# First version of a two-layer cross-attention kernel in raw Bass: five hand-synchronised engine programs that overlap the early half of one batch with the late half of the one before

A Trainium2 kernel in raw Bass, reviewed for correctness before it was run.

## The reference

~~~python
import numpy as np
import jax
import jax.numpy as jnp
def _softmax(x, axis=-1):
    return jax.nn.softmax(x, axis=axis)
def _gelu(x):
    return jax.nn.gelu(x, approximate=True)
def _silu(x):
    return jax.nn.silu(x)
def _sigmoid(x):
    return jax.nn.sigmoid(x)
def _layernorm(x, axis=-1, eps=1e-05):
    m = jnp.mean(x, axis=axis, keepdims=True)
    v = jnp.var(x, axis=axis, keepdims=True)
    return (x - m) / jnp.sqrt(v + eps)
def _scatter_add(tgt, idx, src, axis=0):
    return tgt.at[idx].add(src)
def _segment_sum(src, seg, n):
    return jax.ops.segment_sum(src, seg, n)
kernel_name = 'mk_xattn_seq_d2_seqx_r2_1d3305'
def setup_inputs(seed: int=0):
    np.random.seed(seed)
    _w = jnp.asarray
    def _rec_inputs():
        import jax
        import jax.numpy as jnp
        _rk = jax.random.key(seed)
        x = -0.0003929 + 0.9999 * jax.random.normal(jax.random.fold_in(_rk, 1), (16, 512, 512), jnp.float32)
        _lenS = 512 - jax.random.randint(jax.random.fold_in(_rk, 7), (16,), 0, max(1, 512 // 4) + 1, jnp.int32)
        _lenS2 = 120 - jax.random.randint(jax.random.fold_in(_rk, 8), (16,), 0, max(1, 120 // 4) + 1, jnp.int32)
        _ctx_1024P = jax.random.normal(jax.random.fold_in(_rk, 11), (16, 16, 512), jnp.float32)
        _ctx_1024c = jax.random.dirichlet(jax.random.fold_in(_rk, 511), 0.3 * jnp.ones((16,), jnp.float32), (16, 120))
        _ctx_1024t = jnp.einsum('bsk,bkd->bsd', _ctx_1024c, _ctx_1024P)
        _ctx_1024t = _ctx_1024t * jax.lax.rsqrt(jnp.mean(jnp.square(_ctx_1024t)) + 1e-12) * 0.953939
        ctx_1024 = 2.81802e-05 + 1.00001 * (_ctx_1024t + 0.3 * jax.random.normal(jax.random.fold_in(_rk, 611), (16, 120, 512), jnp.float32))
        return (x, ctx_1024)
    x, ctx_1024 = _rec_inputs()
    def _L0_xattn_setup():
        import jax, jax.numpy as jnp
        import numpy as np
        B, L, D = (32, 256, 512)
        H, DK, DV = (8, 16, 16)
        def _xavier(key, shape):
            fan_in, fan_out = (shape[0], shape[1])
            std = (2.0 / (fan_in + fan_out)) ** 0.5
            return std * jax.random.normal(key, shape, dtype=jnp.float32)
        key = jax.random.key(seed)
        ks = jax.random.split(key, 11)
        return {'Q': jax.random.normal(ks[0], (B, L, D), jnp.float32), 'K': jax.random.normal(ks[1], (B, L, D), jnp.float32), 'V': jax.random.normal(ks[2], (B, L, D), jnp.float32), 'W_q': _xavier(ks[3], (D, H * DK)), 'W_k': _xavier(ks[4], (D, H * DK)), 'W_v': _xavier(ks[5], (D, H * DV)), 'W_o': _xavier(ks[6], (H * DV, D)), 'w1': _xavier(ks[7], (D, D)), 'b1': jnp.zeros((D,), jnp.float32), 'w2': _xavier(ks[8], (D, D)), 'b2': jnp.zeros((D,), jnp.float32)}
    _L0_xattn_all = _L0_xattn_setup()
    _L0_xattn_in = {k: v for k, v in _L0_xattn_all.items() if k in ('W_q', 'W_k', 'W_v', 'W_o', 'w1', 'b1', 'w2', 'b2')}
    del _L0_xattn_all
    def _L1_xattn_setup():
        import jax, jax.numpy as jnp
        import numpy as np
        B, SR, SF, D = (8, 1024, 1024, 512)
        key = jax.random.key(seed)
        k1, k2 = jax.random.split(key)
        H_real = jax.random.normal(k1, (B, SR, D), dtype=jnp.float32)
        H_fake = jax.random.normal(k2, (B, SF, D), dtype=jnp.float32)
        return {'H_real': H_real, 'H_fake': H_fake}
    _L1_xattn_all = _L1_xattn_setup()
    _L1_xattn_in = {k: v for k, v in _L1_xattn_all.items() if k in ()}
    del _L1_xattn_all
    return {'x': x, 'ctx_1024': ctx_1024, 'L0_xattn_W_q': _L0_xattn_in['W_q'], 'L0_xattn_W_k': _L0_xattn_in['W_k'], 'L0_xattn_W_v': _L0_xattn_in['W_v'], 'L0_xattn_W_o': _L0_xattn_in['W_o'], 'L0_xattn_w1': _L0_xattn_in['w1'], 'L0_xattn_b1': _L0_xattn_in['b1'], 'L0_xattn_w2': _L0_xattn_in['w2'], 'L0_xattn_b2': _L0_xattn_in['b2']}
def reference(x, ctx_1024, L0_xattn_W_q, L0_xattn_W_k, L0_xattn_W_v, L0_xattn_W_o, L0_xattn_w1, L0_xattn_b1, L0_xattn_w2, L0_xattn_b2):
    import jax
    import jax.numpy as jnp
    def _L0_xattn_ref(Q, K, V, W_q, W_k, W_v, W_o, w1, b1, w2, b2):
        import jax, jax.numpy as jnp
        import numpy as np
        B, L, D = (32, 256, 512)
        H, DK, DV = (8, 16, 16)
        def _xavier(key, shape):
            fan_in, fan_out = (shape[0], shape[1])
            std = (2.0 / (fan_in + fan_out)) ** 0.5
            return std * jax.random.normal(key, shape, dtype=jnp.float32)
        b, lq, _ = Q.shape
        lk = K.shape[1]
        Qh = (Q @ W_q).reshape(b, lq, H, DK)
        Kh = (K @ W_k).reshape(b, lk, H, DK)
        Vh = (V @ W_v).reshape(b, lk, H, DV)
        scale = 1.0 / jnp.sqrt(jnp.float32(DK))
        scores = jnp.einsum('bqhd,bkhd->bhqk', Qh, Kh) * scale
        attn = jax.nn.softmax(scores, axis=-1)
        ctx = jnp.einsum('bhqk,bkhd->bqhd', attn, Vh).reshape(b, lq, H * DV)
        attn_out = ctx @ W_o
        X = Q + attn_out
        h = jax.nn.relu(X @ w1.T + b1)
        ffn_out = h @ w2.T + b2
        return ffn_out + X
    def _L1_xattn_ref(H_real, H_fake):
        import jax, jax.numpy as jnp
        import numpy as np
        B, SR, SF, D = (8, 1024, 1024, 512)
        scores = jnp.einsum('brd,bfd->brf', H_real, H_fake)
        weights = jax.nn.softmax(scores, axis=-1)
        context = jnp.einsum('brf,bfd->brd', weights, H_fake)
        return H_real + context
    x = _L0_xattn_ref(x, ctx_1024, ctx_1024, L0_xattn_W_q, L0_xattn_W_k, L0_xattn_W_v, L0_xattn_W_o, L0_xattn_w1, L0_xattn_b1, L0_xattn_w2, L0_xattn_b2)
    x = _L1_xattn_ref(x, ctx_1024)
    return x
_drawn_inputs = setup_inputs
def setup_inputs(seed=0):
    import zlib
    import numpy as np
    out = dict(_drawn_inputs(seed))
    spreads = {'L0_xattn_b1': (0.0, 0.1), 'L0_xattn_b2': (0.0, 0.1)}
    factors = {}
    for name, (base, spread) in spreads.items():
        noise = np.random.default_rng([zlib.crc32(name.encode()), seed]).standard_normal(out[name].shape)
        drawn = base * np.exp(spread * noise) if base else spread * noise
        out[name] = jnp.asarray(drawn.astype(out[name].dtype))
    for name, factor in factors.items():
        out[name] = (out[name] * factor).astype(out[name].dtype)
    return out
~~~

## The kernel

A first version; none has passed the check yet.

The kernel computes multi-head cross-attention, output projection, residual and feed-forward, then a second single-head attention over the same context, in a transposed layout with the model dimension on partitions. Each step runs the first attention of batch `a = b + 1` beside the feed-forward and second attention of batch `b`, with every dependency carried by counting semaphores. Head maxima come from a cheap fp32r ranking matmul. They are transposed and fed back as extra contraction rows, so that one fp32 matmul yields shifted scores with keys on partitions. Values and softmax sums accumulate in 32-column tiles, two heads per tile.

~~~python
import concourse.bass as bass
from concourse import mybir
from concourse.alu_op_type import AluOpType
from contextlib import ExitStack
BATCHES, QUERIES, DIM, KEYS = 16, 512, 512, 120
HEADS, HEAD_DIM = 8, 16
PART = 128
CHUNKS = DIM // PART
TILES = QUERIES // PART
PROJ = HEADS * HEAD_DIM
HALF = HEADS // 2
SCALE = HEAD_DIM ** -0.5
LOW_HEADS = 6
LOW_ROWS = LOW_HEADS * HEAD_DIM
MAX_COLS = LOW_ROWS + HEADS
HEAD_ORDER = [0, 2, 4, 6, 1, 3, 5, 7]
def cross_attention_ffn_attention(nc, xT_d, ctx_d, ctxT_d, wq_d, wk_d, wv_d, wo_d, w1T_d, b1_d, w2T_d, b2_d,
                                  ident_d, head_rows_d, shift_rows_d, outT_d):
    fp32, fp32r = mybir.dt.float32, mybir.dt.float32r
    ACT, AX = mybir.ActivationFunctionType, mybir.AxisListType
    ADD, MULT = AluOpType.add, AluOpType.mult
    with ExitStack() as ctx:
        def sb(name, shape, dt=fp32):
            return ctx.enter_context(nc.sbuf_tensor(name, shape, dt))
        def bank(name):
            return ctx.enter_context(nc.psum_tensor(name, [PART, 512], fp32))
        def sem(name):
            return ctx.enter_context(nc.semaphore(name))
        wq = sb("wq", [PART, CHUNKS, PROJ])
        wk = sb("wk", [PART, CHUNKS, PROJ])
        wv = sb("wv", [PART, CHUNKS, PROJ])
        wo = sb("wo", [PROJ, DIM])
        w1T = sb("w1T", [PART, CHUNKS, DIM])
        w2T = sb("w2T", [PART, CHUNKS, DIM])
        b1 = sb("b1", [PART, CHUNKS])
        b2 = sb("b2", [PART, CHUNKS])
        ident = sb("ident", [PART, PART])
        head_rows = sb("head_rows", [PART, HEADS])
        shift_rows = sb("shift_rows", [PART, HEADS])
        ones_cols = sb("ones_cols", [KEYS, 2, 32])
        xT = [sb(f"xT{p}", [PART, CHUNKS, QUERIES]) for p in range(2)]
        keysT = [sb(f"keysT{p}", [PART, CHUNKS, KEYS]) for p in range(2)]
        keys = [sb(f"keys{p}", [KEYS, DIM]) for p in range(2)]
        kT = sb("kT", [PROJ, KEYS])
        k_blocks = sb("k_blocks", [PROJ, HEADS, KEYS], fp32r)
        k_shift = sb("k_shift", [PART, HEADS, KEYS])
        v_half = sb("v_half", [KEYS, HEADS, 32])
        qT_round = sb("qT_round", [PROJ, QUERIES], fp32r)
        qT_low = sb("qT_low", [PART, QUERIES])
        qT_high = sb("qT_high", [PART, QUERIES])
        neg_max = sb("neg_max", [PART, TILES, MAX_COLS])
        probs = sb("probs", [KEYS, HEADS, QUERIES])
        inv_sum = sb("inv_sum", [PROJ, QUERIES])
        attnT = sb("attnT", [PROJ, QUERIES])
        x1T = sb("x1T", [PART, CHUNKS, QUERIES])
        hT = sb("hT", [PART, CHUNKS, QUERIES])
        x2T = sb("x2T", [PART, CHUNKS, QUERIES])
        late_neg_max = sb("late_neg_max", [PART, TILES])
        late_probs = sb("late_probs", [PART, TILES, KEYS])
        late_sum = sb("late_sum", [PART, TILES])
        late_inv = sb("late_inv", [PART, TILES])
        late_norm = sb("late_norm", [PART, TILES, KEYS])
        late_probsT = sb("late_probsT", [KEYS, QUERIES])
        outT = sb("outT", [PART, CHUNKS, QUERIES])
        late = [bank(f"late{i}") for i in range(2)]
        early = [bank(f"early{i}") for i in range(4)]
        numer = bank("numer")
        denom = bank("denom")
        weights_loaded = sem("weights_loaded")
        kv_weights_loaded = sem("kv_weights_loaded")
        masks_loaded = sem("masks_loaded")
        x_loaded = [sem(f"x_loaded{p}") for p in range(2)]
        keysT_loaded = [sem(f"keysT_loaded{p}") for p in range(2)]
        keys_loaded = [sem(f"keys_loaded{p}") for p in range(2)]
        out_stored = sem("out_stored")
        pool_zeroed = sem("pool_zeroed")
        pool_ready = sem("pool_ready")
        dve_ready = sem("dve_ready")
        kv_mm = sem("kv_mm")
        kT_copied = sem("kT_copied")
        v_copied = sem("v_copied")
        k_built = sem("k_built")
        q_mm = sem("q_mm")
        q_rounded = sem("q_rounded")
        q_low = sem("q_low")
        q_high = sem("q_high")
        rank_mm = sem("rank_mm")
        max_done = sem("max_done")
        max_copied = sem("max_copied")
        maxT_mm = sem("maxT_mm")
        maxT_low = sem("maxT_low")
        maxT_high = sem("maxT_high")
        score_mm = sem("score_mm")
        exp_done = sem("exp_done")
        pv_mm = sem("pv_mm")
        inv_done = sem("inv_done")
        attn_done = sem("attn_done")
        wo_mm = sem("wo_mm")
        x1_done = sem("x1_done")
        up_mm = sem("up_mm")
        h_done = sem("h_done")
        down_mm = sem("down_mm")
        x2_done = sem("x2_done")
        late_score_mm = sem("late_score_mm")
        late_max_done = sem("late_max_done")
        late_exp_done = sem("late_exp_done")
        late_inv_done = sem("late_inv_done")
        late_norm_done = sem("late_norm_done")
        late_T_mm = sem("late_T_mm")
        late_T_copied = sem("late_T_copied")
        out_mm = sem("out_mm")
        out_done = sem("out_done")
        block = ctx.enter_context(nc.Block())
        def run_steps(engine, step):
            step(-1, 1, has_late=False)
            with engine.Fori(0, BATCHES // 2 - 1) as pair:
                step(pair, 0)
                step(pair, 1)
            step(BATCHES // 2 - 1, 0)
            step(BATCHES // 2 - 1, 1, has_early=False)
        @block.sync
        def _(sp):
            def load(b, p):
                sp.dma_start(keysT[p][:, :, :], ctxT_d[bass.ds(b, 1)].rearrange("o p c k -> p (o c) k")).then_inc(keysT_loaded[p], 16)
                sp.dma_start(xT[p][:, :, :], xT_d[bass.ds(b, 1)].rearrange("o p c q -> p (o c) q")).then_inc(x_loaded[p], 16)
                sp.dma_start(keys[p][:, :], ctx_d[bass.ds(b, 1)].rearrange("o k d -> k (o d)")).then_inc(keys_loaded[p], 16)
            sp.dma_start(head_rows[:, :], head_rows_d).then_inc(masks_loaded, 16)
            sp.dma_start(shift_rows[:, :], shift_rows_d).then_inc(masks_loaded, 16)
            sp.dma_start(wk[:, :, :], wk_d).then_inc(kv_weights_loaded, 16)
            sp.dma_start(wv[:, :, :], wv_d).then_inc(kv_weights_loaded, 16)
            sp.dma_start(wq[:, :, :], wq_d).then_inc(weights_loaded, 16)
            load(0, 0)
            sp.dma_start(ident[:, :], ident_d).then_inc(weights_loaded, 16)
            sp.dma_start(wo[:, :], wo_d).then_inc(weights_loaded, 16)
            sp.dma_start(b1[:, :], b1_d).then_inc(weights_loaded, 16)
            sp.dma_start(b2[:, :], b2_d).then_inc(weights_loaded, 16)
            sp.dma_start(w1T[:, :, :], w1T_d).then_inc(weights_loaded, 16)
            sp.dma_start(w2T[:, :, :], w2T_d).then_inc(weights_loaded, 16)
            load(1, 1)
            def step(pair, p, has_late=True, has_early=True, loads=True):
                if not has_late:
                    return
                b = 2 * pair + p
                if loads:
                    sp.wait_ge(x1_done, CHUNKS * b + CHUNKS)
                    sp.dma_start(xT[p][:, :, :], xT_d[bass.ds(b + 2, 1)].rearrange("o p c q -> p (o c) q")).then_inc(x_loaded[p], 16)
                    sp.wait_ge(late_score_mm, b + 1)
                    sp.dma_start(keysT[p][:, :, :], ctxT_d[bass.ds(b + 2, 1)].rearrange("o p c k -> p (o c) k")).then_inc(keysT_loaded[p], 16)
                for c in range(CHUNKS):
                    sp.wait_ge(out_done, CHUNKS * b + c + 1)
                    sp.dma_start(outT_d[bass.ds(b, 1), :, c, :].rearrange("o p q -> p (o q)"), outT[:, c, :]).then_inc(out_stored, 16)
                if loads:
                    sp.dma_start(keys[p][:, :], ctx_d[bass.ds(b + 2, 1)].rearrange("o k d -> k (o d)")).then_inc(keys_loaded[p], 16)
            with sp.Fori(0, BATCHES // 2 - 1) as pair:
                step(pair, 0)
                step(pair, 1)
            step(BATCHES // 2 - 1, 0, loads=False)
            step(BATCHES // 2 - 1, 1, loads=False)
            sp.wait_ge(out_stored, 16 * CHUNKS * BATCHES)
        @block.gpsimd
        def _(pool):
            nc.gpsimd.memset(v_half[:, :, :], 0.0)
            nc.gpsimd.memset(ones_cols[:, :, :], 0.0).then_inc(pool_zeroed, 1)
            pool.wait_ge(pool_zeroed, 1)
            nc.gpsimd.memset(ones_cols[:, 0, 0:16], 1.0)
            nc.gpsimd.memset(ones_cols[:, 1, 16:32], 1.0)
            pool.wait_ge(masks_loaded, 32)
            nc.gpsimd.tensor_copy(k_shift[:, :, :], shift_rows[:, :].unsqueeze(2).to_broadcast([PART, HEADS, KEYS])).then_inc(pool_ready, 1)
            pool.wait_ge(pool_ready, 1)
            def spread(out, rows, heads):
                n, h = rows.stop - rows.start, heads.stop - heads.start
                return nc.gpsimd.tensor_tensor(out[rows, heads, :], kT[rows, :].unsqueeze(1).to_broadcast([n, h, KEYS]),
                                               head_rows[rows, heads].unsqueeze(2).to_broadcast([n, h, KEYS]), MULT)
            def step(pair, p, has_late=True, has_early=True):
                if not has_early:
                    return
                a = 2 * pair + p + 1
                pool.wait_ge(kT_copied, a + 1)
                spread(k_blocks, slice(0, PART), slice(0, HEADS)).then_inc(k_built, 1)
                pool.wait_ge(k_built, 3 * a + 1)
                spread(k_shift, slice(0, LOW_ROWS), slice(0, LOW_HEADS)).then_inc(k_built, 1)
                pool.wait_ge(k_built, 3 * a + 2)
                spread(k_shift, slice(LOW_ROWS, PART), slice(LOW_HEADS, HEADS)).then_inc(k_built, 1)
            run_steps(pool, step)
        @block.scalar
        def _(act):
            act.wait_ge(weights_loaded, 16 * 7)
            act.wait_ge(pool_ready, 1)
            act.wait_ge(dve_ready, 1)
            def step(pair, p, has_late=True, has_early=True):
                b = 2 * pair + p
                a = b + 1
                def project_copies():
                    act.wait_ge(kv_mm, a + 1)
                    nc.scalar.copy(kT[:, :], numer[:, 0:KEYS]).then_inc(kT_copied, 1)
                    halves = numer[0:KEYS, PART:PART + PROJ].rearrange("k (h two d) -> k h two d", two=2, d=HEAD_DIM)
                    pairs = v_half[:, :, :].rearrange("k (h two) c -> k h two c", two=2)
                    nc.scalar.copy(pairs[:, :, 0, 0:HEAD_DIM], halves[:, :, 0, :])
                    nc.scalar.copy(pairs[:, :, 1, HEAD_DIM:2 * HEAD_DIM], halves[:, :, 1, :]).then_inc(v_copied, 1)
                    act.wait_ge(q_mm, a + 1)
                    nc.scalar.copy(qT_round[:, :], denom[:, :]).then_inc(q_rounded, 1)
                    nc.scalar.copy(qT_high[LOW_ROWS:PART, :], denom[LOW_ROWS:PART, :]).then_inc(q_high, 1)
                def relu(c):
                    act.wait_ge(up_mm, CHUNKS * b + c + 1)
                    nc.scalar.activation(hT[:, c, :], late[c % 2][:, :], ACT.Relu, bias=b1[:, c:c + 1]).then_inc(h_done, 1)
                def copy_maxT_high():
                    act.wait_ge(maxT_mm, a + 1)
                    nc.scalar.copy(qT_high[0:HEADS, :], numer[0:HEADS, :]).then_inc(maxT_high, 1)
                def exp(i):
                    act.wait_ge(score_mm, HEADS * a + i + 1)
                    nc.scalar.activation(probs[:, HEAD_ORDER[i], :], early[i % 4][0:KEYS, :], ACT.Exp, scale=SCALE).then_inc(exp_done, 1)
                def late_exps():
                    act.wait_ge(late_max_done, b + 1)
                    for t in range(TILES):
                        nc.scalar.activation(late_probs[:, t, :], late[0][:, t * KEYS:(t + 1) * KEYS], ACT.Exp,
                                             bias=late_neg_max[:, t:t + 1], accum_out=late_sum[:, t:t + 1]).then_inc(late_exp_done, 1)
                def copy_late_probsT():
                    act.wait_ge(late_T_mm, b + 1)
                    nc.scalar.copy(late_probsT[:, :], late[1][0:KEYS, :]).then_inc(late_T_copied, 1)
                if has_early:
                    project_copies()
                if has_late:
                    for c in range(CHUNKS):
                        relu(c)
                if has_early:
                    copy_maxT_high()
                    for i in range(6):
                        exp(i)
                if has_late:
                    late_exps()
                if has_early:
                    exp(6)
                    exp(7)
                if has_late:
                    copy_late_probsT()
            run_steps(act, step)
        @block.vector
        def _(dve):
            nc.vector.memset(neg_max[:, :, :], 0.0)
            nc.vector.memset(qT_low[:, :], 0.0)
            nc.vector.memset(qT_high[:, :], 0.0).then_inc(dve_ready, 1)
            dve.wait_ge(dve_ready, 1)
            dve.wait_ge(weights_loaded, 16 * 7)
            def step(pair, p, has_late=True, has_early=True):
                b = 2 * pair + p
                a = b + 1
                pa = 1 - p
                def copy_q_low():
                    dve.wait_ge(q_rounded, a + 1)
                    nc.vector.tensor_copy(qT_low[0:LOW_ROWS, :], denom[0:LOW_ROWS, :]).then_inc(q_low, 1)
                def maxima(i):
                    t, half = i // 2, i % 2
                    dve.wait_ge(rank_mm, HEADS * a + i + 1)
                    scores = early[i % 4][:, 0:HALF * KEYS].rearrange("q (h k) -> q h k", k=KEYS)
                    nc.vector.reduce_max(neg_max[:, t, HALF * half:HALF * (half + 1)], scores, AX.X, negate=True).then_inc(max_done, 1)
                def copy_maxima():
                    dve.wait_ge(max_done, HEADS * (a + 1))
                    nc.vector.tensor_copy(neg_max[:, :, LOW_ROWS:MAX_COLS], neg_max[:, :, 0:HEADS]).then_inc(max_copied, 1)
                def copy_maxT_low():
                    dve.wait_ge(maxT_mm, a + 1)
                    nc.vector.tensor_copy(qT_low[LOW_ROWS:MAX_COLS, :], numer[LOW_ROWS:MAX_COLS, :]).then_inc(maxT_low, 1)
                def x2(c):
                    dve.wait_ge(down_mm, CHUNKS * b + c + 1)
                    nc.vector.scalar_tensor_tensor(x2T[:, c, :], late[c % 2][:, :], b2[:, c:c + 1], x1T[:, c, :], ADD, ADD).then_inc(x2_done, 1)
                def late_maxima():
                    dve.wait_ge(late_score_mm, b + 1)
                    scores = late[0][:, 0:TILES * KEYS].rearrange("q (t k) -> q t k", k=KEYS)
                    nc.vector.reduce_max(late_neg_max[:, :], scores, AX.X, negate=True).then_inc(late_max_done, 1)
                def late_normalise():
                    dve.wait_ge(late_exp_done, TILES * (b + 1))
                    nc.vector.reciprocal(late_inv[:, :], late_sum[:, :]).then_inc(late_inv_done, 1)
                    dve.wait_ge(late_inv_done, b + 1)
                    nc.vector.tensor_tensor(late_norm[:, :, :], late_probs[:, :, :],
                                            late_inv[:, :].unsqueeze(2).to_broadcast([PART, TILES, KEYS]), MULT).then_inc(late_norm_done, 1)
                def normalise():
                    dve.wait_ge(pv_mm, a + 1)
                    nc.vector.reciprocal(inv_sum[:, :], denom[:, :]).then_inc(inv_done, 1)
                    dve.wait_ge(inv_done, a + 1)
                    nc.vector.tensor_tensor(attnT[:, :], numer[:, :], inv_sum[:, :], MULT).then_inc(attn_done, 1)
                def out(c):
                    dve.wait_ge(out_mm, CHUNKS * b + c + 1)
                    if c == 0:
                        dve.wait_ge(out_stored, 16 * CHUNKS * b)
                    nc.vector.tensor_tensor(outT[:, c, :], late[c % 2][:, :], x2T[:, c, :], ADD).then_inc(out_done, 1)
                def x1(c):
                    dve.wait_ge(wo_mm, CHUNKS * a + c + 1)
                    nc.vector.tensor_tensor(x1T[:, c, :], early[c][:, :], xT[pa][:, c, :], ADD).then_inc(x1_done, 1)
                if has_early:
                    copy_q_low()
                    for i in range(HEADS):
                        maxima(i)
                    copy_maxima()
                if has_late:
                    x2(0)
                if has_early:
                    copy_maxT_low()
                if has_late:
                    for c in range(1, CHUNKS):
                        x2(c)
                    late_maxima()
                    late_normalise()
                if has_early:
                    normalise()
                if has_late:
                    for c in range(CHUNKS):
                        out(c)
                if has_early:
                    for c in range(CHUNKS):
                        x1(c)
            run_steps(dve, step)
        @block.tensor
        def _(pe):
            def step(pair, p, has_late=True, has_early=True):
                b = 2 * pair + p
                a = b + 1
                pa, turn = 1 - p, pair + p
                def project_kv():
                    pe.wait_ge(keysT_loaded[pa], 16 * (turn + 1))
                    if not has_late:
                        pe.wait_ge(kv_weights_loaded, 32)
                    pe.wait_ge(attn_done, a)
                    for c in range(CHUNKS):
                        nc.tensor.matmul(numer[:, 0:KEYS], wk[:, c, :], keysT[pa][:, c, :], start=c == 0, stop=c == CHUNKS - 1)
                    for c in range(CHUNKS):
                        last = nc.tensor.matmul(numer[0:KEYS, PART:PART + PROJ], keysT[pa][:, c, :], wv[:, c, :],
                                                start=c == 0, stop=c == CHUNKS - 1)
                    last.then_inc(kv_mm, 1)
                def project_q():
                    pe.wait_ge(x_loaded[pa], 16 * (turn + 1))
                    if not has_late:
                        pe.wait_ge(weights_loaded, 16 * 7)
                    for c in range(CHUNKS):
                        last = nc.tensor.matmul(denom[:, :], wq[:, c, :], xT[pa][:, c, :], start=c == 0, stop=c == CHUNKS - 1)
                    last.then_inc(q_mm, 1)
                def rank(i):
                    t, half = i // 2, i % 2
                    if i == 0:
                        pe.wait_ge(k_built, 3 * a + 1)
                        pe.wait_ge(q_rounded, a + 1)
                    if i < 4:
                        pe.wait_ge(x1_done, CHUNKS * a)
                    else:
                        pe.wait_ge(max_done, HEADS * a + i - 3)
                    nc.tensor.matmul(early[i % 4][:, 0:HALF * KEYS], qT_round[:, t * PART:(t + 1) * PART],
                                     k_blocks[:, HALF * half:HALF * (half + 1), :], start=True, stop=True).then_inc(rank_mm, 1)
                def transpose_maxima():
                    pe.wait_ge(max_copied, a + 1)
                    pe.wait_ge(v_copied, a + 1)
                    for t in range(TILES):
                        last = nc.tensor.transpose(numer[0:MAX_COLS, t * PART:(t + 1) * PART], neg_max[:, t, :], ident[:, :])
                    last.then_inc(maxT_mm, 1)
                def score(i):
                    h = HEAD_ORDER[i]
                    if i == 0:
                        pe.wait_ge(k_built, 3 * a + 3)
                        pe.wait_ge(q_low, a + 1)
                        pe.wait_ge(q_high, a + 1)
                        pe.wait_ge(maxT_low, a + 1)
                        pe.wait_ge(maxT_high, a + 1)
                    if i >= 4:
                        pe.wait_ge(exp_done, HEADS * a + i - 3)
                    q = qT_low if h < LOW_HEADS else qT_high
                    nc.tensor.matmul(early[i % 4][0:KEYS, :], k_shift[:, h, :], q[:, :], start=True, stop=True).then_inc(score_mm, 1)
                def weigh_values(odd):
                    for j in range(HALF):
                        pe.wait_ge(exp_done, HEADS * a + HALF * odd + j + 1)
                        h, tile = 2 * j + odd, slice(32 * j, 32 * j + 32)
                        nc.tensor.matmul(numer[tile, :], v_half[:, h, :], probs[:, h, :], start=not odd, stop=bool(odd), tile_position=(0, 32 * j))
                    for j in range(HALF):
                        h, tile = 2 * j + odd, slice(32 * j, 32 * j + 32)
                        last = nc.tensor.matmul(denom[tile, :], ones_cols[:, odd, :], probs[:, h, :], start=not odd, stop=bool(odd), tile_position=(0, 32 * j))
                    if odd:
                        last.then_inc(pv_mm, 1)
                def project_out(c):
                    if c == 0:
                        pe.wait_ge(attn_done, a + 1)
                    nc.tensor.matmul(early[c][:, :], wo[:, c * PART:(c + 1) * PART], attnT[:, :], start=True, stop=True).then_inc(wo_mm, 1)
                def up(f):
                    pe.wait_ge(x1_done, CHUNKS * (b + 1))
                    if f < 2:
                        pe.wait_ge(out_done, CHUNKS * b)
                    else:
                        pe.wait_ge(h_done, CHUNKS * b + f - 1)
                    for c in range(CHUNKS):
                        last = nc.tensor.matmul(late[f % 2][:, :], w1T[:, c, f * PART:(f + 1) * PART], x1T[:, c, :],
                                                start=c == 0, stop=c == CHUNKS - 1)
                    last.then_inc(up_mm, 1)
                def down(d):
                    if d < 2:
                        pe.wait_ge(h_done, CHUNKS * (b + 1))
                    else:
                        pe.wait_ge(x2_done, CHUNKS * b + d - 1)
                    for c in range(CHUNKS):
                        last = nc.tensor.matmul(late[d % 2][:, :], w2T[:, c, d * PART:(d + 1) * PART], hT[:, c, :],
                                                start=c == 0, stop=c == CHUNKS - 1)
                    last.then_inc(down_mm, 1)
                def late_scores():
                    pe.wait_ge(x2_done, CHUNKS * (b + 1))
                    for t in range(TILES):
                        for c in range(CHUNKS):
                            last = nc.tensor.matmul(late[0][:, t * KEYS:(t + 1) * KEYS], x2T[:, c, t * PART:(t + 1) * PART],
                                                    keysT[p][:, c, :], start=c == 0, stop=c == CHUNKS - 1)
                    last.then_inc(late_score_mm, 1)
                def late_transpose():
                    pe.wait_ge(late_norm_done, b + 1)
                    for t in range(TILES):
                        last = nc.tensor.transpose(late[1][0:KEYS, t * PART:(t + 1) * PART], late_norm[:, t, :], ident[:, :])
                    last.then_inc(late_T_mm, 1)
                def output(c):
                    if c == 0:
                        pe.wait_ge(late_T_copied, b + 1)
                        pe.wait_ge(keys_loaded[p], 16 * (pair + 1))
                    if c >= 2:
                        pe.wait_ge(out_done, CHUNKS * b + c - 1)
                    nc.tensor.matmul(late[c % 2][:, :], keys[p][:, c * PART:(c + 1) * PART], late_probsT[:, :],
                                     start=True, stop=True).then_inc(out_mm, 1)
                if has_early:
                    project_kv()
                    project_q()
                if has_late:
                    up(0)
                    up(1)
                if has_early:
                    for i in range(4):
                        rank(i)
                if has_late:
                    up(2)
                if has_early:
                    rank(4)
                    rank(5)
                if has_late:
                    up(3)
                if has_early:
                    rank(6)
                    rank(7)
                if has_late:
                    down(0)
                if has_early:
                    transpose_maxima()
                if has_late:
                    down(1)
                if has_early:
                    score(0)
                    score(1)
                if has_late:
                    down(2)
                if has_early:
                    score(2)
                    score(3)
                if has_late:
                    down(3)
                if has_early:
                    score(4)
                    score(5)
                if has_late:
                    late_scores()
                if has_early:
                    score(6)
                    score(7)
                    weigh_values(0)
                    weigh_values(1)
                if has_late:
                    late_transpose()
                    for c in range(CHUNKS):
                        output(c)
                if has_early:
                    for c in range(CHUNKS):
                        project_out(c)
            run_steps(pe, step)
def kernel(x, ctx_1024, L0_xattn_W_q, L0_xattn_W_k, L0_xattn_W_v, L0_xattn_W_o,
           L0_xattn_w1, L0_xattn_b1, L0_xattn_w2, L0_xattn_b2):
    import numpy as np
    import concourse.bacc as bacc
    from concourse.bass_utils import run_bass_kernel_spmd
    def by_partition(w):
        w = np.asarray(w)
        return w.reshape(CHUNKS, PART, w.shape[1]).transpose(1, 0, 2)
    x, ctx = np.asarray(x), np.asarray(ctx_1024)
    row, head = np.arange(PART)[:, None], np.arange(HEADS)[None, :]
    shift = np.where(head < LOW_HEADS, row == LOW_ROWS + head, row == head)
    inputs = {
        "xT": x.reshape(BATCHES, QUERIES, CHUNKS, PART).transpose(0, 3, 2, 1),
        "ctx": ctx,
        "ctxT": ctx.reshape(BATCHES, KEYS, CHUNKS, PART).transpose(0, 3, 2, 1),
        "wq": by_partition(L0_xattn_W_q),
        "wk": by_partition(L0_xattn_W_k),
        "wv": by_partition(L0_xattn_W_v),
        "wo": np.asarray(L0_xattn_W_o),
        "w1T": by_partition(np.asarray(L0_xattn_w1).T),
        "b1": np.asarray(L0_xattn_b1).reshape(CHUNKS, PART).T,
        "w2T": by_partition(np.asarray(L0_xattn_w2).T),
        "b2": np.asarray(L0_xattn_b2).reshape(CHUNKS, PART).T,
        "ident": np.eye(PART, dtype=np.float32),
        "head_rows": (row // HEAD_DIM == head).astype(np.float32),
        "shift_rows": shift.astype(np.float32),
    }
    inputs = {name + "_dram": np.ascontiguousarray(a) for name, a in inputs.items()}
    nc = bacc.Bacc("TRN2", target_bir_lowering=False, num_devices=1)
    args = [nc.dram_tensor(name, a.shape, mybir.dt.from_np(a.dtype), kind="ExternalInput").ap()
            for name, a in inputs.items()]
    outT = nc.dram_tensor("outT_dram", (BATCHES, PART, CHUNKS, QUERIES), mybir.dt.float32, kind="ExternalOutput").ap()
    cross_attention_ffn_attention(nc, *args, outT)
    result = run_bass_kernel_spmd(nc, [inputs], core_ids=[0]).results[0]["outT_dram"]
    return np.ascontiguousarray(result.transpose(0, 3, 2, 1)).reshape(BATCHES, QUERIES, DIM)
~~~

## The check

The check is the build for the chip, then a run in the instruction-level simulator with its race detector on. The run must end, and the outputs must be finite and agree with the reference within bounds. The ways it can end:

A. it passes
B. a data race: two accesses to the same memory (SBUF, PSUM or DRAM) that nothing orders, a PSUM bank conflict among them
C. a semaphore race: a wait that different increments can meet, or an increment or clear that is not ordered with a wait and can change what the wait sees
D. deadlock or hang: instructions wait on each other for ever, whether the build finds the cycle, the simulator stops, or the run times out
E. NaN or inf turns up in an output or on the way
F. wrong values: finite, but they differ from the reference by more than the check allows
G. a read of memory that was never written or still holds another tile's data, or an access out of bounds
H. the build refuses the kernel: no space, an operand or instruction that the hardware rules do not allow, or a check of the builder such as low-precision accumulation
I. the chip stops the program with an error

## The review, before the run

**PSUM banks.** Eight are allocated: two `late`, four `early`, `numer` and `denom`.
- `numer` goes K/V projection, transposed maxima, weighted values. `project_kv` waits `attn_done, a`. The transposes wait `v_copied, a + 1`, which follows the `kT` copy on the same engine. `score(0)` waits `maxT_low` and `maxT_high` before `weigh_values` overwrites the bank.
- `denom`: `score(0)` waits `q_low` and `q_high`, and the next `project_q` follows the `attn_done` wait.
- `early`: `rank(0..3)` wait `x1_done, CHUNKS * a`; later ranks wait `max_done` at 8a+i-3, which is `maxima(i-4)`. Scores 4–7 wait `exp_done` in the same form. `project_out` follows the wait for 8a+8 exps.
- `late`: up, down, late scores, transpose and output each wait for the reader two uses back. `output(0)` on `late[0]` is safe because `late_norm_done` follows all four `late_exp_done` increments.

**Two engines in one bank.** ACT copies `denom[LOW_ROWS:PART, :]` while DVE copies `denom[0:LOW_ROWS, :]`, and DVE first waits `q_rounded`, so ACT's whole-bank read is over. ACT reads `numer[0:HEADS]` while DVE reads `numer[LOW_ROWS:MAX_COLS]`. These are quadrant 3 against 0–2, and 0 against 3. The Trainium skill's page "PSUM — Partial Sum Buffer" puts collisions at bank × 32-partition quadrant, so both pairs are clear. A detector working per whole bank would object.

**Accumulation.** `start=not odd` opens one group per quadrant, and nothing else writes `numer` or `denom` before the odd heads close them. The same page gives the cleared region as the bank times the written quadrants, so the four tiles do not clear each other. Groups sharing a bank in `project_kv` and `late_scores` run one after another.

**SBUF reuse.**
- `kT`, `k_blocks` and `k_shift` are rewritten only after the next `kv_mm`, behind PE's `k_built, 3 * a + 3` wait and its own reads.
- `hT`, `x2T`, `probs`, `late_probs`, `late_norm` and `late_probsT` close through PE order.
- - Same-engine read-after-write is waited for: `max_done`, `inv_done`, `late_inv_done`. So is same-engine write-after-write behind the fills: `dve_ready`, `pool_zeroed`, `pool_ready`.

**DMA.** `weights_loaded` gets seven loads against `16 * 7`; both 32-waits have two loads. `xT` reload follows `x1_done`, `keysT` reload follows `late_score_mm`, and `keys` reload follows the fourth `out_done`. `out_stored` rises 64 per batch, and DVE waits for 64b before batch b can add any. For b = 15, `keys_loaded[1]` needs 128: one first load plus seven in the loop.

**Deadlock.** One steady step was walked in order on all engines. `down(2)` needs `x2(0)`, which DVE runs before `copy_maxT_low`. ACT stops in `late_exps` only after `exp(5)`, and PE issues `late_scores` before `score(6)`. DVE reaches `out(0)` after `pv_mm`, which PE raises before `output`. The first and last steps drop matching halves everywhere.

**Layouts and values.** Row 16h+d equals 32j+16·odd+d, matching `v_half` and `ones_cols`. `HEAD_ORDER` places head 2j+odd at exp index 4·odd+j. `shift_rows` selects row 96+h for heads 0–5 and row h for heads 6–7, where the negated maxima land. `neg_max`, `qT_low`, `qT_high`, `v_half` and `k_shift` are filled before their partial writes. Rounding touches only the maximum, which cancels in the softmax; the remaining matmuls are fp32. Both weight transposes, the biases and the output layout match the reference.

**Space and operands.** SBUF use is about 126 KiB per partition, with 47 semaphores. No DVE instruction has two PSUM inputs, and partial partition ranges start at 0 or 96.

**Least trusted.** Builder acceptance comes first: the 3-D `k_blocks[:, HALF * half:HALF * (half + 1), :]` against a 2-D 480-column output, the GpSimd fp32r output, fp32 column tiles, and merging the size-one `o` in the dynamic DMA views. The shared-bank reads come second.

A 72%, B 8%, C 2%, D 3%, E 1%, F 4%, G 2%, H 7%, I 1%

Forecast: A

## The result

The version passed the check.

## Why

The pass agrees with the code trace. No variant with a wait removed is shown, so every slip below is worked out from the code and was not run.

**Two readers in `denom`.** ACT first copies the whole bank with `nc.scalar.copy(qT_round[:, :], denom[:, :]).then_inc(q_rounded, 1)`. DVE waits `dve.wait_ge(q_rounded, a + 1)` before it reads `denom[0:LOW_ROWS, :]`. What may overlap is ACT's read of rows 96 to 127 with DVE's read of rows 0 to 95. `LOW_ROWS` is 6 × 16 = 96, a multiple of 32, so the two reads share no quadrant. A DVE wait on `q_mm` in its place would leave ACT's whole-bank read unordered with DVE's read. With `LOW_HEADS = 5` the split would fall at row 80, inside a quadrant, which is not a legal start.

**`numer`, used three times per step.** `project_kv` waits `pe.wait_ge(attn_done, a)`. The transposes wait `pe.wait_ge(v_copied, a + 1)`. `score(0)` waits both `maxT_low` and `maxT_high`, so both copies are finished before `weigh_values` writes the bank. Without the `maxT_high` wait, PE could read `qT_high` while ACT was still writing rows 0 to 7.

**Accumulation in quarters.** `start=not odd, stop=bool(odd)` opens a group for the even head and closes it with the odd head in the same 32 partitions. Under the bank × quadrant rule that the review cites, the four starts in one bank do not clear each other. On a chip, `start=True` on the odd head would overwrite the even head's 16 rows of `numer` and its sums in `denom` with zeros, so `normalise` would take the reciprocal of zero: a failure of values, with nothing out of order.

**Interleaving of the two halves.** On PE, `score(0)` stands before `down(2)`. On DVE, `copy_maxT_low` stands before `x2(2)`. If `x2(2)` stood before `copy_maxT_low`, DVE would wait on `down_mm` for `down(2)`, while PE stood earlier at `score(0)` waiting on `maxT_low`. That is a cycle. ACT has a similar limit: `score(5)` needs exps 0 and 1 and stands before `late_scores`, so `late_exps` may not be placed before `exp(1)`. The code places it after `exp(5)`.

**Buffers refilled by DMA.** `keysT[p]` serves both attentions of a batch, and its reload waits `sp.wait_ge(late_score_mm, b + 1)`, the second use. Waiting only for `x1_done`, as the `xT` reload does, would let the DMA overwrite keys that `late_scores` still reads. `out(0)` waits `16 * CHUNKS * b`, all 64 increments of each earlier batch, and batch b can add none before that.

**Numbers.** The fp32r tiles `qT_round` and `k_blocks` feed only the ranking matmuls. The scores come from `k_shift`, `qT_low` and `qT_high`, all fp32. An inexact maximum is one shift for all 120 keys of a query and head, so it cancels between `numer` and `denom`. `shift_rows` picks row 96 + h for heads 0 to 5 and row h for heads 6 and 7, which are the rows where the negated maxima are copied. In `k_shift` the other rows of that part (the rest of 96 to 127 for heads 0 to 5, the rest of 0 to 95 for heads 6 and 7) stay zero from the initial fill, so the maxima of other heads there add nothing.

**What the pass settles.** The builder took the fp32r output from GpSimd, the three-dimensional moving operand, the fp32 column tiles and the merged size-one DMA dimension.

**What it leaves unsettled.** It gives no error margin. It also does not show whether the detector judges banks by quadrant, or whether the two readers of `denom` or `numer` actually overlapped in time.

## On a chip

A simulator pass does not show how the chip behaves when ACT and DVE read `denom`, or `numer`, at the same moment, nor how fp32 and fp32r matmul results there compare with the bounds; no chip run is shown. For the shared banks, the Trainium skill's page "PSUM — Partial Sum Buffer" reports that engine pairs on different quadrants of one bank ran clean on trn2, and the code keeps to different quadrants. For the numerics, nothing shown decides.

## The review in hindsight

The forecast was right. The deciding step was to treat the shared-bank reads by partition range: "These are quadrant 3 against 0–2, and 0 against 3", after first noting that DVE waits `q_rounded`, so the whole-bank copy is over. The walk of one steady step across all engines closed the other large risk, a cycle between the interleaved halves.

Builder acceptance was rightly left as the least trusted place. Reading the code could not close it, and the pass did.

Two statements are loose. The remark that "partial partition ranges start at 0 or 96" overlooks `tile = slice(32 * j, 32 * j + 32)`, whose matmul outputs in `numer` and `denom` also start at 32 and 64. These are legal quadrant starts, matched by `tile_position=(0, 32 * j)`, so the conclusion stands. The space figure is nearer 126,000 bytes, about 123 KiB per partition, well inside the limit either way.

## What to carry to other kernels

When two engines share a PSUM bank, compare their partition ranges by 32-partition quadrant, reads against reads included, and find the wait that ends any whole-bank access first. When two pipeline halves are interleaved by hand, write each engine's order side by side and check that every wait's producer can be reached without passing the waiter's own later work. For a buffer with two consumers, such as keys used by both attentions, the reload must wait for every consumer, or for a last one that the others are known to finish before.
